# A change to a kernel

A Trainium2 kernel in raw Bass. Each change is traced through the code before it is run; then its result is given, and at the end why.

## The inputs

The reference program's inputs, by name, type and shape:

~~~text
x: float32 [8, 512, 256]
ctx_1024: float32 [8, 512, 256]
mask_BxSxS2_if1: int32 [8, 512, 512]
L0_ffn_gate_w: float32 [8, 256]
L0_ffn_gate_up_proj: float32 [8, 2048, 256]
L0_ffn_down_proj: float32 [8, 256, 1024]
L1_xattn_Wq: float32 [256, 256]
L1_xattn_bq: float32 [256]
L1_xattn_Wk: float32 [256, 256]
L1_xattn_bk: float32 [256]
L1_xattn_Wv: float32 [256, 256]
L1_xattn_bv: float32 [256]
L1_xattn_Wo: float32 [256, 256]
L1_xattn_bo: float32 [256]
L1_ffn_Wq: float32 [256, 512]
L1_ffn_Wkv: float32 [256, 1024]
L1_ffn_Ws: float32 [256, 8]
L1_ffn_Wo: float32 [8, 64, 256]
L1_ffn_bo: float32 [8, 256]
~~~

## The kernel

This version passes the check below. Parts that the changes do not touch are left out, as marked.

~~~python
from contextlib import ExitStack
import concourse.bass as bass
from concourse import mybir
ALU = mybir.AluOpType
ACT = mybir.ActivationFunctionType
AX = mybir.AxisListType
F32 = mybir.dt.float32
BF16 = mybir.dt.bfloat16
F32R = mybir.dt.float32r
I32 = mybir.dt.int32
U32 = mybir.dt.uint32
P = 128
B, S, D = 8, 512, 256
KC = D // P
TB = S // P
NT = B * TB
E, F = 8, 1024
FC = F // P
TOPK = 2
XT = 2 * P
MAXT = NT * TOPK * P // XT + E - 1
CAP = NT * P + XT
EPS = 1e-5
HEADS, DK = 16, 16
G, HG = 4, 4
SH, SDK, STOP = 8, 64, 3
# ... lines 27 to 30 left out
    def sb(self, name, shape, dt=F32):
        return self.ctx.enter_context(self.nc.sbuf_tensor(f"{self.tag}_{name}", shape, dt))
    def ps(self, name, shape, dt=F32):
        return self.ctx.enter_context(self.nc.psum_tensor(f"{self.tag}_{name}", shape, dt))
    def sem(self, name):
        self.sems.append(self.ctx.enter_context(self.nc.semaphore(f"{self.tag}_{name}")))
        return self.sems[-1]
def constants(nc, ident, before, ones, iota8):
    with ExitStack() as ctx:
        m = Names(nc, ctx, "const")
        filled, done = m.sem("filled"), m.sem("done")
        block = ctx.enter_context(nc.Block())
        @block.gpsimd
        def _(pool):
            pool.memset(ident[:, :], 0.0).then_inc(filled, 1)
            pool.memset(before[:, :], 0.0).then_inc(filled, 1)
            pool.memset(ones[:, :], 1.0).then_inc(done, 1)
            for e in range(E):
                pool.memset(iota8[:, e:e + 1], float(e)).then_inc(done, 1)
            pool.wait_ge(filled, 2)
            pool.affine_select(out=ident[:, :], in_=ident[:, :], compare_op=ALU.not_equal, fill=1.0,
                               base=0, pattern=[[-1, P]], channel_multiplier=1).then_inc(done, 1)
            pool.affine_select(out=before[:, :], in_=before[:, :], compare_op=ALU.is_ge, fill=1.0,
                               base=0, pattern=[[-1, P]], channel_multiplier=1).then_inc(done, 1)
            pool.wait_ge(done, E + 3)
# ... lines 56 to 63 left out
def feature_attention(nc, io, x_in, ctxT_in, x, stats, ident, k_d, v_d):
    with ExitStack() as ctx:
# ... lines 66 to 79 left out
        at = m.sb("at", [P, 2, KC, S])
# ... lines 81 to 107 left out
        def _(sp):
# ... lines 109 to 111 left out
            for w, name in ((wk, "wkT"), (wv, "wvT")):
                sp.dma_start(w[:, :, :], io[name].rearrange("(c p) n -> p c n", p=P)).then_inc(kv_w_in, 16)
            sp.dma_start(bk[:, :], io["bk"].rearrange("(c p) -> p c", p=P), allow_slow_non_contiguous=True).then_inc(kv_w_in, 16)
# ... lines 115 to 215 left out
        def _(dve):
# ... lines 217 to 230 left out
            def normalise(tile):
                for i in range(TB):
                    t = tile + i
                    dve.tensor_scalar(xn[:, i, :], x[:, bass.ds(t, 1), :], mv[:, bass.ds(t, 1), 0],
                                      rstd[:, bass.ds(t, 1)], ALU.subtract, ALU.mult).then_inc(xn_ready, 1)
# ... lines 236 to 259 left out
            def attend(b, par):
# ... lines 261 to 263 left out
                for c in range(KC):
                    dve.scalar_tensor_tensor(out=at[:, par, c, :], in0=ex[:, c, :], scalar=rsum[:, c:c + 1],
                                             in1=ctxT[:, c, bass.ds(b * S, S)], op0=ALU.mult, op1=ALU.mult).then_inc(at_ready, 1)
            def add(b, par):
                dve.wait_ge(att_ready, b + 1)
                dve.tensor_tensor(x[:, bass.ds(b * TB, TB), :], att[par][:, :, :], x[:, bass.ds(b * TB, TB), :], ALU.add).then_inc(x_added, 1)
                dve.wait_ge(x_added, b + 3)
                for i in range(TB):
                    dve.bn_stats(stats[:, bass.ds(b * TB + i, 1), :], x[:, bass.ds(b * TB + i, 1), :]).then_inc(st2_done, 1)
# ... lines 273 to 282 left out
def load_expert(queue, io, e, raw, w_in):
    queue.dma_start(raw[0][:, :, :], io["gateupT"][e].rearrange("(c p) f -> p c f", p=P)).then_inc(w_in, 16)
    queue.dma_start(raw[1][:, :, :], io["downT"][e].rearrange("(c p) d -> p c d", p=P)).then_inc(w_in, 16)
def split_expert(pool, e, raw, parts, ones, w_in, loads, heads_done, w_ready):
# ... lines 287 to 290 left out
    pool.wait_ge(w_in, 32 * loads)
# ... lines 292 to 299 left out
def route(nc, io, rows, outs, x, stats, ident, before, ones, iota8, xn, weight, place, tile_at, row_base, raw, parts, w_in, heads_done, w_ready):
    with ExitStack() as ctx:
# ... lines 302 to 341 left out
        step, piece_ready = m.sem("step"), m.sem("piece_ready")
# ... lines 343 to 349 left out
        def _(sp):
            sp.dma_start(gateT[:, :, :], io["gateT"].rearrange("(c p) e -> p c e", p=P)).then_inc(gate_in, 16)
            load_expert(sp, io, 0, raw, w_in)
            sp.wait_ge(zero_set, 1)
            sp.dma_start(outs[NT * TOPK * P:MAXT * XT, :].rearrange("(p r) d -> p r d", p=P),
                         zeros[:, 0:D].rearrange("p (a d) -> p a d", a=1).to_broadcast([P, MAXT * XT // P - NT * TOPK, D])).then_inc(spare_zeroed, 16)
# ... lines 356 to 358 left out
            for e in range(E):
                at = sp.value_load(pad_at[0:1, e:e + 1], min_val=0, max_val=(E - 1) * CAP + NT * P)
                sp.dma_start(rows[bass.ds(at, XT), :].rearrange("(p r) d -> p (r d)", p=P), zeros[:, :]).then_inc(padded, 16)
# ... lines 362 to 364 left out
        def _(pe):
# ... lines 366 to 373 left out
            def ranks(g):
# ... lines 375 to 383 left out
                pe.matmul(out[:, :, :], ones[:, :], cum[:, g:g + 1, :].to_broadcast([P, TB, E]), start=False, stop=True).then_inc(rank_ready, 1)
# ... lines 385 to 401 left out
        def _(act):
# ... lines 403 to 405 left out
            for t in range(NT):
# ... lines 407 to 410 left out
                if t >= 2 * TB and t % 2 == 0:
                    i = (t - 2 * TB) // 2
                    w, part = pieces[i]
                    if i == 0:
                        act.wait_ge(w_in, 32)
# ... lines 416 to 419 left out
        def _(pool):
# ... lines 421 to 427 left out
            pool.wait_ge(scattered, 16 * NT * TOPK)
        @block.vector
        def _(dve):
            n = [0]
            def then(ins):
                n[0] += 1
                ins.then_inc(step, 1)
                dve.wait_ge(step, n[0])
# ... lines 436 to 457 left out
            def count(g):
# ... lines 459 to 524 left out
def experts(nc, io, rows, outs, ident, ones, tile_at, row_base, bias, flag, raw, parts, w_in, w_more, heads_done, w_ready, done_sems):
    with ExitStack() as ctx:
# ... lines 527 to 555 left out
        def _(sp):
            for e in range(E):
                base = sp.value_load(row_base[0:1, e:e + 1], min_val=0, max_val=(E - 1) * CAP)
                with sp.Fori(bound(sp, e), bound(sp, e + 1)) as g:
                    sp.wait_ge(xtp_ready, g + 1)
                    sp.dma_start(xin[:, :, :], rows[bass.ds(sp.snap(g * XT + base), XT), :].rearrange("(h p) d -> p h d", p=P)).then_inc(x_in, 16)
# ... lines 562 to 573 left out
        def _(pe):
# ... lines 575 to 582 left out
            for e in range(E):
                pe.wait_ge(w_ready, e + 1)
                with pe.Fori(bound(pe, e), bound(pe, e + 1)) as g:
                    pe.wait_ge(xl_ready, g + 1)
                    for q in range(Q):
                        if q >= 2:
                            pe.wait_ge(h_ready, g * Q + (q - 1))
                        for w, out, done in ((0, gp[q % 2], g_ready), (F, up[q % 2], u_ready)):
# ... lines 591 to 598 left out
                            last.then_inc(done, 1)
# ... lines 600 to 616 left out
        def _(act):
# ... lines 618 to 621 left out
            act.dma_start(outs[0:P, 0:P], y[:, 0, 0:P]).then_inc(stored, 16)
# ... lines 623 to 626 left out
            tiles = bound(act, E)
            with act.Fori(0, tiles) as g:
                act.wait_ge(made_ready, g + 1)
                piece = (g % PIECES) * (2 * P)
                act.dma_start(raw_m[:, :, :], io["masks"][bass.ds(piece, 2 * P), :].rearrange("(h p) n -> p h n", p=P)).then_inc(raw_in, 16)
# ... lines 632 to 645 left out
                act.dma_start(outs[bass.ts(g, XT), :].rearrange("(h p) d -> p h d", p=P), y[:, :, :]).then_inc(stored, 16)
                act.wait_ge(made_ready, g + 2)
                act.dma_start(bias[bass.ds(piece, 2 * P), :].rearrange("(h p) n -> p h n", p=P), made[:, :, :]).then_inc(bias_stored, 16)
            act.wait_ge(stored, tiles * 16 + 16)
            act.wait_ge(bias_stored, tiles * 16 + 16)
            act.copy(y[:, 0, 0:1], ident[:, 0:1])
        @block.vector
        def _(dve):
# ... lines 654 to 678 left out
            tiles = bound(dve, E)
            dve.wait_ge(least_ready, tiles + 1)
# ... lines 681 to 683 left out
def cross_attention(nc, io, outs, x, weight, place, ident, ones, bias, flag, q_d, k_d, v_d, weights, w_in, s_weights, s_wo):
    with ExitStack() as ctx:
        m = Names(nc, ctx, "ca")
        HALF, RM = P // 2, 3 * DK
        wq, wo, bq, bv, bo = (weights[n] for n in ("wq", "wo", "bq", "bv", "bo"))
        ident16, tiny16 = m.sb("ident16", [P, P], BF16), m.sb("tiny16", [P, P], BF16)
# ... lines 690 to 696 stand in the diff
        nb, nbT = m.sb("nb", [P, 2, TB, S], BF16), m.sb("nbT", [P, 3, TB, S], BF16)
        rv = m.sb("rv", [P, S])
        qf = m.sb("qf", [P, KC, S])
        qp = m.sb("qp", [P, 2, KC, S], F32R)
        q_stack = [m.sb(f"q_stack{g}", [P, HG // 2, S], F32R) for g in range(G)]
        k_stack = [m.sb(f"k_stack{g}", [P, HG // 2, S], F32R) for g in range(G)]
        tick = m.sb("tick", [P, 1])
        s_raw = dict(zip(s_weights, [got[0][:, i * KC:(i + 1) * KC, :, :].rearrange("p t j d -> p t (j d)") for i in range(2)]
# ... lines 705 to 707 left out
        mfull, mrow = m.sb("mfull", [HG * TB, P]), m.sb("mrow", [HG * TB, 2, P], F32R)
        pr = m.sb("pr", [P, 2, HG, S])
        vw = m.sb("vw", [P, G, TB, HG, 32])
        avs, rec = m.sb("avs", [P, S]), m.sb("rec", [P, TB, HG])
        on = m.sb("on", [P, TB, D])
        outT = m.sb("outT", [P, KC, S])
        na = [m.ps(f"na{i}", [P, 2, S]) for i in range(2)]
        st = [m.ps(f"st{i}", [P, S]) for i in range(2)]
# ... lines 716 to 722 stand in the diff
        qp_ready = m.sem("qp_ready")
        q_head, q_stored, half_stored = m.sem("q_head"), m.sem("q_stored"), [m.sem(f"half_stored{c}") for c in range(KC)]
        vw_in = [m.sem(f"vw_in{g}") for g in range(G)]
        stack_in = [m.sem(f"stack_in{g}") for g in range(G)]
        na_full, max_done, st_full, exp_done = m.sem("na_full"), m.sem("max_done"), m.sem("st_full"), m.sem("exp_done")
        mh_ready, ml_ready, m_in = m.sem("mh_ready"), m.sem("ml_ready"), m.sem("m_in")
        av_done, av_free = m.sem("av_done"), m.sem("av_free")
        rec_ready, bo_added = m.sem("rec_ready"), m.sem("bo_added")
        misc_full, misc_free = m.sem("misc_full"), m.sem("misc_free")
# ... lines 732 to 745 stand in the diff
        def jobs_at(g, r):
            return [(n, j[0]) for n, j in enumerate(JOBS) if j[1:] == (g, r)]
        def number(name):
# ... lines 749 to 754 stand in the diff
                sp.dma_start(nb[:, par, :, :], bias[bass.ds(b * S, S), :].rearrange("(t p) n -> p t n", p=P)).then_inc(nb_in, 16)
            def load_bias_T(b, par):
                sp.dma_start(nbT[:, par, :, :], bias[bass.ds(b * S + B * S, S), :].rearrange("(t p) n -> p t n", p=P)).then_inc(nbT_in, 16)
            def store_half(c):
                sp.wait_ge(qp_ready, c + 1)
                sp.dma_start(q_d[0:2 * D, :].rearrange("(r c p) n -> p r c n", r=2, p=P)[:, :, c, :], qp[:, :, c, :].bitcast(F32)).then_inc(half_stored[c], 16)
            def store_q(b):
                sp.wait_ge(qp_ready, b * KC + KC)
                sp.dma_start(q_d[bass.ds(b * 2 * D, 2 * D), :].rearrange("(r c p) n -> p r c n", r=2, p=P),
                             qp[:, :, :, :].bitcast(F32)).then_inc(q_stored, 16)
            def rows_of(dram, b, r, j, g):
                return dram[bass.ds(b * 2 * D + r * D + g * HG * DK, HG * DK), :].rearrange("(i j d) n -> j d i n", j=2, d=DK)[j]
            def load_k(g, b):
                for j in range(2):
                    for r in range(3):
                        lo = j * HALF + r * DK
                        sp.dma_start(k_stack[g][lo:lo + DK, :, :].bitcast(F32), rows_of(k_d, b, r // 2, j, g)).then_inc(stack_in[g], 16)
                    lo = j * HALF + RM
                    sp.dma_start(q_stack[g][lo:lo + 2, :, :].bitcast(F32),
                                 zrow[:, :].rearrange("p (a n) -> p a n", a=1).to_broadcast([2, HG // 2, S])).then_inc(stack_in[g], 16)
            def load_q(g, b):
                for j in range(2):
                    for r in range(3):
                        lo = j * HALF + r * DK
                        sp.dma_start(q_stack[g][lo:lo + DK, :, :].bitcast(F32), rows_of(q_d, b, r % 2, j, g)).then_inc(stack_in[g], 16)
# ... lines 780 to 800 stand in the diff
            store_q(1)
            sp.wait_ge(added, 3 * TB)
            for n in s_weights:
                sp.dma_start(s_raw[n][:, :, :], io[n].rearrange("(c p) n -> p c n", p=P)).then_inc(sw_in, 16)
            sp.dma_start(s_wo[:, :, :], io["sWo"].rearrange("(c p) n -> p c n", p=P)).then_inc(sw_in, 16)
            with sp.Fori(0, B) as b:
# ... lines 807 to 809 left out
                load_bias((b + 1) % B, (b + 1) % 2)
                load_bias_T((b + 2) % B, (b + 2) % 3)
                for g in range(G):
# ... lines 813 to 816 left out
                    load_q(g, (b + 1) % B)
                    if g < G - 1:
                        sp.wait_ge(av_done, b * G * TB + (g * TB + 2 * TB))
# ... lines 820 to 826 stand in the diff
            sp.wait_ge(nbT_in, 16 * (B + 2))
            sp.wait_ge(m_in, 64 * (B * G + 1))
            sp.wait_ge(sw_in, 16 * 4)
        @block.tensor
        def _(pe):
# ... lines 832 to 834 left out
            def max_rows(n, a, par):
                bank_free(n)
                pe.wait_ge(max_done, a * RUNS + RUNS + 2)
                pe.transpose(misc[0:HG * TB, 0:P], negmax[:, par, :, :, :].rearrange("p j i t -> p (j i t)"), ident[:, :]).then_inc(misc_full, 1)
            def output(n, c):
                bank_free(n)
                for t in range(2):
                    tok = (2 * c + t) * P
                    for i in range(KC):
                        last = pe.matmul(misc[:, t * D:(t + 1) * D], outT[:, i, tok:tok + P], wo[:, i, :], start=(i == 0), stop=(i == KC - 1))
# ... lines 845 to 856 left out
            def prepare(n, name, b):
                bank_free(n)
                c = int(name[-1]) if name[-1].isdigit() else 0
                if name == "bo":
                    pe.wait_ge(bvb_ready, KC)
                    for i in range(KC):
                        last = pe.matmul(misc[:, 0:D], bvb[:, i, :], wo[:, i, :], start=(i == 0), stop=(i == KC - 1))
                elif name == "rv":
# ... lines 865 to 867 left out
                elif name[0] == "x":
# ... lines 869 to 871 left out
                else:
                    for i in range(KC):
                        last = pe.matmul(misc[:, :], wq[:, i, c * P:(c + 1) * P], xT[:, i, :], start=(i == 0), stop=(i == KC - 1))
                last.then_inc(misc_full, 1)
            def score_a(g, b, s, a, masked):
# ... lines 877 to 883 stand in the diff
                    pe.wait_ge(max_done, a * RUNS + r + 1)
                if masked:
                    pe.matmul(na[r % 2][:, i, :], ident16[:, :], nb[:, b % 2, t, :], start=True, stop=False)
                last = pe.matmul(na[r % 2][:, i, :], q_stack[g][rows, i, t * P:(t + 1) * P], k_stack[g][rows, i, :],
# ... lines 888 to 890 left out
            def score_b(g, b, s, u, masked):
                t, i, j = s // HG, s % 2, s // 2 % 2
                rows = slice(j * HALF, (j + 1) * HALF)
# ... lines 894 to 898 left out
                pe.matmul(st[i][:, :], k_stack[g][rows, i, t * P:(t + 1) * P], q_stack[g][rows, i, :],
                          start=not masked, stop=True).then_inc(st_full, 1)
            def values(g, t):
                for h in range(HG):
# ... lines 903 to 905 left out
            def all_units(masked):
                for g in range(2):
                    for r in range(RUNS):
                        for s in (2 * r, 2 * r + 1):
                            score_a(g, 0, s, g, masked)
                        for n, (name, b, spot) in enumerate(FIRST):
                            if spot == g * RUNS + r:
# ... lines 913 to 916 left out
                with pe.Fori(0, B) as b:
                    for g in range(G):
                        u = b * G + g
                        for r in range(RUNS):
# ... lines 921 to 927 left out
                            elif r % 2 == 0:
                                pe.wait_ge(exp_done, u * SLOTS + (HG * t + HG + 2))
# ... lines 930 to 933 left out
                            for n, name in jobs_at(g, r):
# ... lines 935 to 937 left out
                                elif name[0] == "n":
                                    queries(job, u)
                                elif name[0] == "t":
                                    features(job, int(name[1]))
                                elif name[0] == "o":
# ... lines 943 to 956 stand in the diff
            with pe.Else():
                all_units(False)
            pe.wait_ge(exp_done, B * G * SLOTS + 2)
            values(G - 1, TB - 1)
            for n, name in enumerate(LAST, B * nj + nf):
                if name[0] == "n":
                    queries(n, B * G)
                elif name[0] == "t":
# ... lines 965 to 968 left out
        def _(act):
            def load_k(g):
                for j in range(2):
                    for r in range(3):
                        lo = j * HALF + r * DK
                        act.dma_start(k_stack[g][lo:lo + DK, :, :].bitcast(F32),
                                      k_d[r // 2 * D + g * HG * DK:r // 2 * D + (g + 1) * HG * DK, :].rearrange("(i j d) n -> j d i n", j=2, d=DK)[j]).then_inc(stack_in[g], 16)
                    lo = j * HALF + RM
                    act.dma_start(q_stack[g][lo:lo + 2, :, :].bitcast(F32),
                                  zrow[:, :].rearrange("p (a n) -> p a n", a=1).to_broadcast([2, HG // 2, S])).then_inc(stack_in[g], 16)
            def evacuate(n, name, b):
                c = int(name[-1]) if name != "m" else 0
                act.wait_ge(misc_full, n + 1)
                if name == "m":
                    act.copy(mfull[:, :], misc[0:HG * TB, 0:P]).then_inc(misc_free, 1)
                elif name[0] == "t":
                    act.copy(outT[:, c, :], misc[:, :]).then_inc(misc_free, 1)
                else:
                    act.copy(xT[:, c, :], misc[:, :]).then_inc(misc_free, 1)
            def take(u, n):
                act.wait_ge(av_done, u * TB + TB)
                act.wait_ge(misc_full, n)
                act.copy(avs[:, :], av[:, :]).then_inc(av_free, 1)
            for g in range(G):
# ... lines 993 to 1003 stand in the diff
            with act.Fori(0, B) as b:
                for g in range(G):
                    u = b * G + g
                    for r in range(RUNS):
                        for s in (2 * r, 2 * r + 1):
                            act.wait_ge(st_full, u * SLOTS + s + 1)
                            if s % HG == 0:
                                act.wait_ge(av_done, u * TB + s // HG + 3)
                            act.activation(pr[:, s // HG % 2, s % HG, :], st[s % 2][:, :], ACT.Exp, scale=DK ** -0.5).then_inc(exp_done, 1)
                        for n, name in jobs_at(g, r):
                            if name[0] in "xmt":
                                evacuate(b * nj + (nf + n), name, b + 2)
# ... lines 1016 to 1018 left out
            for n, name in enumerate(LAST, B * nj + nf):
                if name[0] == "t":
                    evacuate(n, name, B)
        @block.gpsimd
        def _(pool):
# ... lines 1024 to 1026 left out
                pool.wait_ge(ve_ready, b + 1)
                pool.tensor_tensor(wk1[:, 0, :], wk1[:, 2, :], wk1[:, 4, :], ALU.pow).then_inc(rs_step, 1)
            def split_q(c, n, b):
                pool.wait_ge(misc_free, n + 1)
                if isinstance(b, int):
                    if b == 1:
                        pool.wait_ge(half_stored[c], 16)
                else:
                    pool.wait_ge(q_stored, b * 16 - 16)
                pool.tensor_tensor(qp[:, 0, c, :].rearrange("p (t n) -> p t n", n=P), qf[:, c, :].rearrange("p (t n) -> p t n", n=P),
                                   ones[:, :].rearrange("p (a n) -> p a n", a=1).to_broadcast([P, TB, P]), ALU.mult).then_inc(q_head, 1)
                pool.wait_ge(q_head, b * KC + c + 1)
                pool.tensor_tensor(qp[:, 1, c, :], qf[:, c, :], qp[:, 0, c, :].bitcast(F32), ALU.subtract).then_inc(qp_ready, 1)
            def split_rows(n, g, a):
# ... lines 1041 to 1043 left out
                pool.tensor_tensor(mrow[:, 0, :], mfull[:, :], ones[0:HG * TB, :], ALU.mult).then_inc(mh_ready, 1)
# ... lines 1045 to 1047 left out
                pool.tensor_tensor(tick[:, :], ones[:, 0:1], ones[:, 0:1], ALU.mult)
                for r in range(2):
                    for j in range(2):
                        row = j * HALF + RM + r
                        pool.dma_start(q_stack[g][row:row + 1, :, :].bitcast(F32).rearrange("a i (t n) -> a (i t) n", n=P),
                                       mrow[j * 2 * TB:(j + 1) * 2 * TB, r, :].bitcast(F32)).then_inc(m_in, 16)
            def add_bias(b):
# ... lines 1055 to 1076 stand in the diff
            for c in range(KC):
                split_q(c, first(f"q{c}", 1), 1)
            root(2)
            def units(b, more):
                for g in range(G):
                    u = b * G + g
                    split_rows(b * nj + (nf + [n for n, j in enumerate(JOBS) if j[0] == "m"][g]), (g + 1) % G, u + 1)
                    if more and g == 0:
                        pool.wait_ge(added, b * TB + AHEAD * TB)
# ... lines 1086 to 1092 stand in the diff
                        root(b + AHEAD)
                    if g >= 2:
                        split_q(g - 2, b * nj + (nf + number(f"q{g - 2}")), b + 2)
            with pool.Fori(0, B - AHEAD) as b:
                units(b, True)
            with pool.Fori(B - AHEAD, B) as b:
                units(b, False)
            pool.wait_ge(sw_in, 16 * 4)
            for n in s_weights:
                pool.tensor_tensor(s_weights[n][:, 0, :, :].rearrange("p c (t n) -> p (c t) n", n=P), s_raw[n][:, :, :].rearrange("p c (t n) -> p (c t) n", n=P),
                                   ones[:, :].rearrange("p (a n) -> p a n", a=1).to_broadcast([P, KC * SH * SDK // P, P]), ALU.mult).then_inc(swh_ready, 1)
            for i, n in enumerate(s_weights):
                pool.wait_ge(swh_ready, i + 1)
                pool.tensor_tensor(s_weights[n][:, 1, :, :], s_raw[n][:, :, :], s_weights[n][:, 0, :, :].bitcast(F32), ALU.subtract).then_inc(swl_ready, 1)
            pool.wait_ge(swl_ready, 3)
        @block.vector
# ... lines 1109 to 1120 stand in the diff
                                                 in1=x[:, one(t), :], op0=ALU.mult, op1=ALU.add).then_inc(added if step else first_in, 1)
# ... lines 1122 to 1133 stand in the diff
                dve.wait_ge(rs_step, b * 5 + 1)
                dve.tensor_tensor(z, y, y, ALU.mult).then_inc(rs_step, 1)
                dve.wait_ge(rs_step, b * 5 + 2)
                dve.tensor_tensor(z, wk1[:, 2, :], z, ALU.mult).then_inc(rs_step, 1)
# ... lines 1138 to 1141 left out
            def normalise(b, mean_b, tiles=range(TB), last=False):
                for i in tiles:
# ... lines 1144 to 1150 left out
            def evacuate(n, name, b, a, bx, bx_free=None):
                dve.wait_ge(misc_full, n + 1)
                c = int(name[-1]) if name[-1].isdigit() else 0
                if name == "bo":
                    dve.tensor_tensor(bo[:, :], misc[:, 0:D], bo[:, :], ALU.add).then_inc(misc_free, 1)
                elif name == "rv":
                    dve.tensor_scalar(rv[:, :], misc[:, :], 0.5 - S, None, ALU.is_gt).then_inc(misc_free, 1)
                elif name[0] == "q":
                    if not (isinstance(b, int) and b == 0):
                        dve.wait_ge(qp_ready, b * KC)
                    dve.scalar_tensor_tensor(out=qf[:, c, :], in0=misc[:, :], scalar=bq[:, c:c + 1], in1=rv[:, :],
                                             op0=ALU.add, op1=ALU.mult).then_inc(misc_free, 1)
                elif name[0] == "n":
                    heads = misc[:, :].rearrange("p (t h r) -> p t h r", t=TB, r=32)
                    dve.reciprocal(rec[:, :, :], heads[:, :, :, DK]).then_inc(rec_ready, 1)
                    dve.wait_ge(rec_ready, a)
                    dve.tensor_tensor(on[:, :, (c - 1) % G * HG * DK:((c - 1) % G + 1) * HG * DK].rearrange("p t (h d) -> p t h d", d=DK),
                                      heads[:, :, :, 0:DK],
                                      rec[:, :, :].rearrange("p t (h a) -> p t h a", a=1).to_broadcast([P, TB, HG, DK]),
                                      ALU.mult).then_inc(misc_free, 1)
                else:
                    dve.wait_ge(bo_added, bx_free)
                    t = bx * TB + 2 * c
                    dve.tensor_tensor(x[:, bass.ds(t, 2), :], misc[:, :].rearrange("p (t n) -> p t n", t=2),
                                      x[:, bass.ds(t, 2), :], ALU.add).then_inc(misc_free, 1)
# ... lines 1176 to 1185 left out
            dve.wait_ge(max_done, 2)
            dve.wait_ge(exp_done, 2)
            dve.memset(pr[:, :, :, :], 1.0).then_inc(set_late, 1)
# ... lines 1189 to 1204 stand in the diff
            normalise(1, 1)
            spread = {(1, 0): (0, (0, 1)), (1, 1): (0, (2, 3)), (1, 2): (1, (0, 1)), (1, 3): (1, (2, 3)), (1, 4): (2, (0, 1)), (1, 5): (2, (2, 3)), (1, 6): (3, range(TB))}
            for g in range(2):
                for r in range(RUNS):
                    maximum(g, r, g)
                    for n, (name, b, spot) in enumerate(FIRST):
# ... lines 1211 to 1217 stand in the diff
                         (2, 2): (1, (0,)), (2, 4): (1, (1,)), (2, 6): (1, (2,)), (2, 7): (1, (3,)),
                         (3, 0): (2, (0, 1)), (3, 2): (2, (2, 3)), (3, 4): (3, range(TB))}
                norms = {(0, 0): 0, (0, 1): 1, (0, 2): 2, (0, 4): 3}
                for g in range(G):
                    u = b * G + g
                    for r in range(RUNS):
                        maximum(g + 2, r, u + 2)
                        for n, name in jobs_at(g, r):
                            if name[0] not in "xmt":
                                evacuate(b * nj + (nf + n), name, b + 2, u + 1, (b + (B - 1)) % B, b + 1)
                        if more and (g, r) == (0, 0):
                            dve.tensor_copy(pick[:, :, :], place[:, :, bass.ds((b + AHEAD) * TB, TB)]).then_inc(picked, 1)
                        if (g, r) in norms:
                            normalise(b + 2, (b + 2) % B, (norms[g, r],), not more)
                        if more and (g, r) in steps:
                            absorb(b + AHEAD, *steps[g, r], 1, b * (16 * TOPK * TB) + 2 * 16 * TOPK * TB)
                        if more and (g, r) == (3, 6):
                            deviation(b + AHEAD)
            with dve.Fori(0, B - AHEAD) as b:
                units(b, True)
            with dve.Fori(B - AHEAD, B) as b:
                units(b, False)
            for n, name in enumerate(LAST, B * nj + nf):
                if name[0] != "t":
                    evacuate(n, name, None, B * G + 1, B - 1, B + 1)
            dve.wait_ge(misc_free, B * nj + nf + len(LAST))
def self_attention(nc, io, x, mv, rstd, ident, ones, iota8, xT_d, gT_d, weights, wo, bo3):
    with ExitStack() as ctx:
        m = Names(nc, ctx, "sa")
        C = SH // 2
# ... lines 1248 to 1253 left out
        q1, q2, k1, k2 = ([m.sb(f"{n}_{c}", [P, 2, S], F32R) for c in range(C)] for n in ("q1", "q2", "k1", "k2"))
# ... lines 1255 to 1266 left out
        tick, tock = m.sb("tick", [P, 1]), m.sb("tock", [P, 1])
# ... lines 1268 to 1280 left out
        bo, boh, bol = spare[32:32 + SH, 0:D], spare[32:32 + SH, D:2 * D].bitcast(F32R), spare[32:32 + SH, 2 * D:3 * D].bitcast(F32R)
# ... lines 1282 to 1290 left out
        stack_in = [m.sem(f"stack_in{c}") for c in range(C)]
# ... lines 1292 to 1300 left out
        lg_ready, sig_ready, step, gate_ready, gtp_ready, gs_ready = (
            m.sem(n) for n in ("lg_ready", "sig_ready", "step", "gate_ready", "gtp_ready", "gs_ready"))
# ... lines 1303 to 1308 left out
        LOAD = 16 * 13
# ... lines 1310 to 1315 left out
        FIRST = ["q", "k"] * 3 + ["v0a", "m", "v0b"]
# ... lines 1317 to 1320 left out
        GROUPS = ((0, 2), (2, B))
        HALF = NT // 2
# ... lines 1323 to 1330 left out
        def _(sp):
            def load_x(n):
                sp.dma_start(xT[:, :, :, :].bitcast(F32), xT_d.rearrange("(r c p) n -> p r c n", r=2, p=P)[:, :, :, bass.ds(n, S)]).then_inc(xT_in, 16)
            def load_gates(dst, b, done):
                sp.dma_start(dst[0:2 * SH, :].bitcast(F32), gT_d[0:2 * SH, bass.ds(b * S, S)]).then_inc(done, 16)
                sp.dma_start(dst[2 * SH:3 * SH, :].bitcast(F32), gT_d[0:SH, bass.ds(b * S, S)]).then_inc(done, 16)
            def stack(c, pairs, src):
                for dst, lo, name in pairs:
                    for h in range(2):
                        sp.dma_start(dst[c][lo:lo + H, h, :].bitcast(F32), src[name][h * H:(h + 1) * H, :].bitcast(F32)).then_inc(stack_in[c], 16)
            def load_stacks(c, nq, src):
                sp.wait_ge(misc_free, nq + 1)
                stack(c, ((q1, 0, "qh"), (q1, H, "ql"), (q2, 0, "qh")), src)
                sp.dma_start(q2[c][H:H + 2, :, :].bitcast(F32), zrow[:, :].rearrange("p (a n) -> p a n", a=1).to_broadcast([2, 2, S])).then_inc(stack_in[c], 16)
                sp.wait_ge(misc_free, nq + 2)
                stack(c, ((k1, 0, "kh"), (k1, H, "kh"), (k2, 0, "kl")), src)
            sp.dma_start(ws[:, :, :], io["sWs"].rearrange("(c p) e -> p c e", p=P)).then_inc(ws_in, 16)
            sp.dma_start(bo, io["sbo"]).then_inc(bo_in, 16)
# ... lines 1349 to 1355 left out
            for lo, half in ((0, boh), (SH, boh), (2 * SH, bol)):
                sp.dma_start(bo3[lo:lo + SH, :].bitcast(F32), half.bitcast(F32)).then_inc(bo_put, 16)
# ... lines 1358 to 1365 left out
            sp.wait_ge(stack_in[1], LOAD)
# ... lines 1367 to 1371 left out
            with sp.Fori(0, B) as b:
                for g in range(C):
# ... lines 1374 to 1381 left out
                    if g == 2:
                        sp.dma_start(out[:, bass.ds(((b + (B - 1)) % B) * TB, TB), :], x[:, bass.ds(((b + (B - 1)) % B) * TB, TB), :]).then_inc(out_done, 16)
# ... lines 1384 to 1390 left out
            for c in range(C):
                sp.wait_ge(stack_in[c], LOAD * (B + 1 if c < 3 else B))
# ... lines 1393 to 1397 left out
        def _(pe):
# ... lines 1399 to 1405 left out
            def project(n, name, c, b):
                bank_free(n)
                if name[0] == "v":
                    c0, lo = int(name[1]), "ab".index(name[2]) * 2
# ... lines 1410 to 1445 left out
            def score_a(c, b, s, a):
                h, t = s // TB, s % TB
                if s == 0:
                    pe.wait_ge(stack_in[c], b * LOAD + LOAD)
# ... lines 1450 to 1559 left out
        def _(act):
# ... lines 1561 to 1565 left out
            def v_out(n, name):
                c0, lo = int(name[1]), "ab".index(name[2]) * 2
# ... lines 1568 to 1604 left out
            act.copy(boh, bo).then_inc(boh_ready, 1)
            def take_logits(n):
                act.wait_ge(lg_ready, (n + 1) * B // 2)
                act.activation(sig[:, n * HALF:(n + 1) * HALF, :], lg[:, n * HALF:(n + 1) * HALF, :], ACT.Exp, scale=-1.0).then_inc(sig_ready, 1)
# ... lines 1609 to 1661 left out
        def _(pool):
# ... lines 1663 to 1673 left out
            def root(group):
                lo, hi = GROUPS[group][0] * TB, GROUPS[group][1] * TB
                pool.wait_ge(mv_ready, hi)
                pool.tensor_tensor(wk1[:, 2, lo:hi], mv[:, lo:hi, 1], wk1[:, 3, lo:hi], ALU.add).then_inc(ve_ready, 1)
                pool.wait_ge(ve_ready, group + 1)
                pool.tensor_tensor(wk1[:, 0, lo:hi], wk1[:, 2, lo:hi], wk1[:, 4, lo:hi], ALU.pow).then_inc(rs_step, 1)
# ... lines 1680 to 1701 left out
            pool.tensor_tensor(bol, bo, boh.bitcast(F32), ALU.subtract).then_inc(bol_ready, 1)
# ... lines 1703 to 1731 left out
        def _(dve):
# ... lines 1733 to 1746 left out
            def gate(n, u):
# ... lines 1748 to 1752 left out
                dve.memset(tick[:, :], 0.0).then_inc(misc_free, 1)
            def add(n, i, b):
                dve.wait_ge(misc_full, n + 1)
                t = b * TB + 2 * i
                tiles = x[:, t:t + 2, :] if isinstance(b, int) else x[:, bass.ds(t, 2), :]
                dve.tensor_tensor(tiles, misc[:, :].rearrange("p (t n) -> p t n", t=2), tiles, ALU.add).then_inc(misc_free, 1)
            dve.memset(wk1[:, 3, :], EPS).then_inc(wk_set, 1)
            dve.memset(wk1[:, 4, :], -0.5).then_inc(wk_set, 1)
            count = [0]
            def then(ins):
                count[0] += 1
                ins.then_inc(step, 1)
                dve.wait_ge(step, count[0])
# ... lines 1766 to 1771 left out
            def deviation(group):
                lo, hi = GROUPS[group][0] * TB, GROUPS[group][1] * TB
# ... lines 1774 to 1777 left out
                dve.tensor_tensor(z, wk1[:, 2, lo:hi], z, ALU.mult).then_inc(rs_step, 1)
# ... lines 1779 to 1781 left out
                dve.tensor_tensor(rstd[:, lo:hi], y, z, ALU.mult).then_inc(rs_step, 1)
# ... lines 1783 to 1871 left out
def build(nc, io):
    with ExitStack() as ctx:
        m = Names(nc, ctx, "all")
        ident, before, ones = m.sb("ident", [P, P]), m.sb("before", [P, P]), m.sb("ones", [P, P])
# ... lines 1876 to 1884 left out
        outs = nc.dram_tensor("expert_outs", (MAXT * XT, D), F32).ap()
# ... lines 1886 to 1893 left out
        with ExitStack() as c2:
# ... lines 1895 to 1898 left out
            w_in, w_more, heads_done, w_ready = w.sem("w_in"), w.sem("w_more"), w.sem("heads_done"), w.sem("w_ready")
# ... lines 1900 to 1903 left out
        with ExitStack() as c2:
          s = Names(nc, c2, "self")
          s_weights = {n: s.sb(n, [P, 2, KC, SH * SDK], F32R) for n in ("sWq", "sWk", "sWv")}
          s_wo, bo3 = s.sb("wo", [P, SH * SDK // P, D]), s.sb("bo3", [P, D], F32R)
          with ExitStack() as c3:
            w = Names(nc, c3, "cross")
            weights = {"wq": w.sb("wq", [P, KC, D]), "wo": w.sb("wo", [P, KC, D]), "bq": w.sb("bq", [P, KC]), "bv": w.sb("bv", [P, KC]), "bo": w.sb("bo", [P, D])}
            cross_attention(nc, io, outs, x, weight, place, ident, ones, bias, flag, q_d, k_d, v_d, weights, w.sem("w_in"), s_weights, s_wo)
# ... lines 1912 to 1931 left out
def kernel(**inputs):
# ... lines 1933 to 1937 left out
    io = {name: nc.dram_tensor(name, v.shape, mybir.dt.from_np(v.dtype), kind="ExternalInput").ap() for name, v in arrays.items()}
    io["out"] = nc.dram_tensor("out", (B * S, D), F32, kind="ExternalOutput").ap()
# ... lines 1940 to 1942 left out
~~~

## The check

Each version is built for the chip and then run in the instruction-level simulator with its race detector on. The run must end, and the outputs must be finite and agree with the reference within bounds. A version can fail by a data race, a semaphore race, a deadlock, NaN or inf, wrong values, a read of memory that it has not written, or a refusal by the build. The simulator fills memory that was never written with NaN and refuses most reads of bytes that still belong to an earlier tile. The race detector takes semaphore waits and drains, with what follows from them, as order. Queue order serves between TensorE's matmuls and transposes, except in the row-tile case below; on another engine it does not order a compute instruction's write after an earlier compute instruction's read, whatever the distance. It also counts as data races, when nothing orders them, two engines on one PSUM bank and 32-partition quadrant, reads included; two matmuls from different row tiles of one tiling mode into one bank and quadrant; and two Pool instructions in which different Q7 cores both read or both write the same 16 partitions, the cores being counted from each operand's start partition. A wait on an engine's compute instruction covers its earlier compute instructions. Most reads of SBUF or PSUM bytes last written under another tensor's name are refused, padding included.

## Change 1, to the kernel above

~~~diff
--- before.py
+++ after.py
@@ -690,7 +690,7 @@
         bvb = m.sb("bvb", [P, KC, P])
         tock = m.sb("tock", [P, 1])
         pick = m.sb("pick", [P, TOPK, TB], U32)
-        ptick, dtick = m.sb("ptick", [P, 3]), m.sb("dtick", [P, 6])
+        ptick, dtick = m.sb("ptick", [P, 3]), m.sb("dtick", [P, 6 + 2 * TB])
         got = [m.sb(f"got{i}", [P, TB, TOPK, D]) for i in range(2)]
         st6, mv, rstd, wk1 = m.sb("st6", [P, TB, 6]), m.sb("mv", [P, TB, 2]), m.sb("rstd", [P, TB]), m.sb("wk1", [P, 5, TB])
         xn, xT = m.sb("xn", [P, TB, D]), m.sb("xT", [P, KC, S])
@@ -716,7 +716,7 @@
         av, misc = m.ps("av", [P, S]), m.ps("misc", [P, S])
         set_up, set_late, bvb_ready = m.sem("set_up"), m.sem("set_late"), m.sem("bvb_ready")
         picked, ve_ready, wk_set = m.sem("picked"), m.sem("ve_ready"), m.sem("wk_set")
-        gathered = [m.sem(f"gathered{i}") for i in range(2)]
+        gathered, tile_in, wq_in = [m.sem(f"gathered{i}") for i in range(2)], [m.sem(f"tile_in{i}") for i in range(TB)], m.sem("wq_in")
         first_in, added, st_ready, mv_ready, rs_step = (m.sem(n) for n in ("first_in", "added", "st_ready", "mv_ready", "rs_step"))
         nb_in, nbT_in = m.sem("nb_in"), m.sem("nbT_in")
         xn_ready = m.sem("xn_ready")
@@ -732,14 +732,14 @@
         sw_in, swh_ready, swl_ready = m.sem("sw_in"), m.sem("swh_ready"), m.sem("swl_ready")
         block = ctx.enter_context(nc.Block())
         SETUP = 3 + 2 * G
-        LOAD = 16 * 14
+        LOAD, LOAD0 = 16 * 14, 16 * 20
         SLOTS, RUNS = TB * HG, TB * HG // 2
         JOBS = [("m", 0, 0), ("n0", 0, 3), ("t0", 0, 5), ("xT0", 0, 6), ("t1", 0, 7),
                 ("m", 1, 0), ("xT1", 1, 1), ("n1", 1, 3), ("o0", 1, 5), ("rv", 1, 7),
                 ("m", 2, 0), ("o1", 2, 1), ("n2", 2, 3), ("q0", 2, 5),
                 ("m", 3, 0), ("n3", 3, 3), ("q1", 3, 5)]
         LAST = ["n0", "t0", "t1", "o0", "o1"]
-        FIRST = [("xT0", 0, None), ("xT1", 0, None), ("rv", 0, None), ("q0", 0, None), ("q1", 0, None), ("bo", 0, 0), ("xT0", 1, 2), ("xT1", 1, 3),
+        FIRST = [("rv", 0, None), ("xT0", 0, None), ("xT1", 0, None), ("q0", 0, None), ("q1", 0, None), ("bo", 0, 0), ("xT0", 1, 2), ("xT1", 1, 3),
                  ("rv", 1, 5), ("m", 0, 7), ("q0", 1, 10), ("q1", 1, 12)]
         AHEAD = 3
         nj, nf = len(JOBS), len(FIRST)
@@ -749,6 +749,12 @@
             return next(n for n, j in enumerate(JOBS) if j[0] == name)
         def first(name, b):
             return next(n for n, j in enumerate(FIRST) if j[:2] == (name, b))
+        def send_q(queue, g, i):
+            for j in range(2):
+                src = g % 2 * HG * DK + (2 * i + j) * DK
+                for r in range(3):
+                    lo = j * HALF + r * DK
+                    queue.dma_start(q_stack[g][lo:lo + DK, i, :].bitcast(F32), qp[src:src + DK, r % 2, g // 2, :].bitcast(F32)).then_inc(stack_in[g], 16)
         @block.sync
         def _(sp):
             def load_bias(b, par):
@@ -780,21 +786,22 @@
             def load_v(g, b):
                 n = TB * HG * 32
                 sp.dma_start(vw[:, g, :, :, :].rearrange("p t h d -> p (t h d)"), v_d[bass.ds(b * P, P), g * n:(g + 1) * n]).then_inc(vw_in[g], 16)
-            for name in ("wq", "wo"):
-                sp.dma_start(weights[name][:, :, :], io[name + "T"].rearrange("(c p) n -> p c n", p=P)).then_inc(w_in, 16)
-            for name in ("bq", "bv"):
-                sp.dma_start(weights[name][:, :], io[name].rearrange("(c p) -> p c", p=P), allow_slow_non_contiguous=True).then_inc(w_in, 16)
-            sp.dma_start(bo[:, :], io["bo"].rearrange("(a n) -> a n", a=1).to_broadcast([P, D])).then_inc(w_in, 16)
             load_bias_T(0, 0)
-            load_bias(0, 0)
+            sp.dma_start(wq[:, :, :], io["wqT"].rearrange("(c p) n -> p c n", p=P)).then_inc(wq_in, 16)
+            sp.dma_start(bq[:, :], io["bq"].rearrange("(c p) -> p c", p=P), allow_slow_non_contiguous=True).then_inc(wq_in, 16)
             sp.wait_ge(set_up, SETUP)
+            sp.wait_ge(tile_in[TB - 1], 16 * TOPK)
             for g in range(2):
                 load_k(g, 0)
+            sp.dma_start(bv[:, :], io["bv"].rearrange("(c p) -> p c", p=P), allow_slow_non_contiguous=True).then_inc(w_in, 16)
+            sp.dma_start(bo[:, :], io["bo"].rearrange("(a n) -> a n", a=1).to_broadcast([P, D])).then_inc(w_in, 16)
+            sp.dma_start(wo[:, :, :], io["woT"].rearrange("(c p) n -> p c n", p=P)).then_inc(w_in, 16)
+            load_bias(0, 0)
             for c in range(KC):
+                sp.wait_ge(qp_ready, c + 1)
+                for g in range(2 * c, 2 * c + 2):
+                    send_q(sp, g, 0)
                 store_half(c)
-                sp.wait_ge(half_stored[c], 16)
-                for g in range(2 * c, 2 * c + 2):
-                    load_q(g, 0)
             load_bias_T(1, 1)
             for g in range(G - 1):
                 load_v(g, 0)
@@ -820,7 +827,7 @@
                         load_v(g, (b + 1) % B)
                 store_q(b + 2)
             for g in range(G):
-                sp.wait_ge(stack_in[g], (B + 1) * LOAD)
+                sp.wait_ge(stack_in[g], B * LOAD + LOAD0)
                 sp.wait_ge(vw_in[g], 16 * (B + 1 if g < G - 1 else B))
             sp.wait_ge(q_stored, 16 * (B + 1))
             sp.wait_ge(nb_in, 16 * (B + 1))
@@ -877,7 +884,7 @@
                 r, t, i, j = s // 2, s // HG, s % 2, 1 - s // 2 % 2
                 rows = slice(j * HALF, (j + 1) * HALF)
                 if s == 0:
-                    pe.wait_ge(stack_in[g], b * LOAD + LOAD)
+                    pe.wait_ge(stack_in[g], b * LOAD + LOAD0)
                     if masked:
                         pe.wait_ge(nb_in, b * 16 + 16)
                 if i == 0:
@@ -943,14 +950,16 @@
                                     output(job, int(name[1]))
                                 else:
                                     prepare(job, name, b + 2)
-            pe.wait_ge(w_in, 16 * 5)
             pe.wait_ge(set_up, SETUP)
             for n, (name, b, spot) in enumerate(FIRST):
                 if spot is None:
+                    if name == "q0":
+                        pe.wait_ge(wq_in, 32)
                     prepare(n, name, b)
             pe.wait_ge(set_late, 3)
             for t in range(TB - 1):
                 values(G - 1, t)
+            pe.wait_ge(w_in, 16 * 3)
             flagged = pe.value_load(flag[0:1, 0:1], min_val=0, max_val=1)
             with pe.If(flagged > 0):
                 all_units(True)
@@ -993,11 +1002,18 @@
                 act.activation(q_stack[g][:, :, :].rearrange("p i (t n) -> p (i t) n", n=P),
                                ones[:, :].rearrange("p (a n) -> p a n", a=1).to_broadcast([P, 2 * TB, P]), ACT.Copy, scale=0.0).then_inc(set_up, 1)
             act.wait_ge(set_up, SETUP)
+            act.wait_ge(tile_in[TB - 1], 16 * TOPK)
             for g in range(2, G):
                 load_k(g)
-            act.wait_ge(w_in, 16 * 5)
             for n, (name, b, spot) in enumerate(FIRST):
-                if name[0] in "xm":
+                if name[0] in "xm" and spot is None:
+                    evacuate(n, name, b)
+            for g in range(G):
+                if g % 2 == 0:
+                    act.wait_ge(qp_ready, g // 2 + 1)
+                send_q(act, g, 1)
+            for n, (name, b, spot) in enumerate(FIRST):
+                if name[0] in "xm" and spot is not None:
                     evacuate(n, name, b)
             act.wait_ge(set_late, 3)
             act.activation(tock[:, :], ident[:, 0:1], ACT.Exp)
@@ -1055,22 +1071,23 @@
                 pool.wait_ge(xn_ready, b * TB + TB)
                 pool.tensor_tensor(x[:, bass.ds(b * TB, TB), :], x[:, bass.ds(b * TB, TB), :],
                                    bo[:, :].rearrange("p (a n) -> p a n", a=1).to_broadcast([P, TB, D]), ALU.add).then_inc(bo_added, 1)
-            def gather(b, tile, i):
+            def gather(b, tile, done, i):
                 for j in range(TOPK):
                     at = place[:, j, b * TB + tile:b * TB + tile + 1] if isinstance(b, int) else pick[:, j, tile:tile + 1]
-                    pool.indirect_dma_start(got[i][:, tile, j, :], None, outs, bass.IndirectOffsetOnAxis(ap=at, axis=0)).then_inc(gathered[i], 16)
-            for b in range(2):
-                for tile in range(TB):
-                    gather(b, tile, b)
+                    pool.indirect_dma_start(got[i][:, tile, j, :], None, outs, bass.IndirectOffsetOnAxis(ap=at, axis=0)).then_inc(done, 16)
+            for tile in range(TB):
+                gather(0, tile, tile_in[tile], 0)
             pool.wait_ge(wk_set, 2)
             root(0)
+            for tile in range(TB):
+                gather(1, tile, gathered[1], 1)
             for c in range(KC):
                 split_q(c, first(f"q{c}", 0), 0)
             root(1)
             pool.wait_ge(added, TB)
             pool.tensor_tensor(ptick[:, 1:2], ones[:, 0:1], ones[:, 0:1], ALU.mult)
             for tile in range(TB):
-                gather(2, tile, 0)
+                gather(2, tile, gathered[0], 0)
             pool.wait_ge(set_late, 3)
             pool.tensor_tensor(ptick[:, 2:3], ones[:, 0:1], ones[:, 0:1], ALU.mult)
             split_rows(first("m", 0), 0, 0)
@@ -1086,7 +1103,7 @@
                         pool.wait_ge(picked, b + 1)
                         pool.tensor_tensor(ptick[:, 0:1], ones[:, 0:1], ones[:, 0:1], ALU.mult)
                         for tile in range(TB):
-                            gather(b + AHEAD, tile, 1)
+                            gather(b + AHEAD, tile, gathered[1], 1)
                     if g == 1:
                         add_bias(b)
                     if more and g == 3:
@@ -1109,12 +1126,14 @@
         def _(dve):
             def one(t):
                 return slice(t, t + 1) if isinstance(t, int) else bass.ds(t, 1)
-            def absorb(b, step, tiles, i, count):
+            def absorb(b, step, tiles, i, count, done=None, tick=0):
                 for tile in tiles:
                     t = b * TB + tile
                     if step < 2:
                         if step:
                             dve.wait_ge(first_in, t + 1)
+                        elif done is not None:
+                            dve.wait_ge(done, count)
                         elif tile == 0:
                             dve.wait_ge(gathered[i], count)
                         dve.scalar_tensor_tensor(out=x[:, one(t), :], in0=got[i][:, tile, step, :], scalar=weight[:, step, one(t)],
@@ -1122,12 +1141,12 @@
                     elif step == 2:
                         if tile == tiles[0]:
                             dve.wait_ge(added, t + len(tiles))
-                            dve.memset(dtick[:, tile // 2:tile // 2 + 1], 0.0)
+                            dve.memset(dtick[:, tick + tile // 2:tick + tile // 2 + 1] if not tick else dtick[:, tick + tile:tick + tile + 1], 0.0)
                         dve.bn_stats(st6[:, tile, :], x[:, one(t), :]).then_inc(st_ready, 1)
                     else:
                         if tile == tiles[0]:
                             dve.wait_ge(st_ready, t + len(tiles))
-                            dve.memset(dtick[:, 2:3], 0.0)
+                            dve.memset(dtick[:, 2:3] if not tick else dtick[:, tick + TB + tile:tick + TB + tile + 1], 0.0)
                         dve.bn_aggr(mv[:, tile, :], st6[:, tile, :]).then_inc(mv_ready, 1)
             def deviation(b):
                 y, z = wk1[:, 0, :], wk1[:, 1, :]
@@ -1189,16 +1208,19 @@
             dve.memset(vw[:, G - 1, :, :, 0:DK], 0.0).then_inc(set_late, 1)
             dve.memset(vw[:, G - 1, :, :, DK:32], 1.0).then_inc(set_late, 1)
             dve.memset(on[:, :, :], 0.0).then_inc(bo_added, 1)
-            for step in range(4):
-                absorb(0, step, range(TB), 0, 16 * TOPK * TB)
+            evacuate(0, "rv", 0, None, None)
+            for tile in range(TB):
+                for step in range(4):
+                    absorb(0, step, (tile,), 0, 16 * TOPK, tile_in[tile], 6)
             deviation(0)
             normalise(0, 0)
-            dve.wait_ge(w_in, 16 * 5)
+            dve.wait_ge(wq_in, 32)
+            for n, (name, b, spot) in enumerate(FIRST):
+                if spot is None and name[0] == "q":
+                    evacuate(n, name, b, None, None)
+            dve.wait_ge(w_in, 16 * 3)
             for c in range(KC):
                 dve.tensor_copy(bvb[:, c, :], bv[:, c:c + 1].to_broadcast([P, P])).then_inc(bvb_ready, 1)
-            for n, (name, b, spot) in enumerate(FIRST):
-                if spot is None and name[0] != "x":
-                    evacuate(n, name, b, None, None)
             for step in range(4):
                 absorb(1, step, range(TB), 1, 16 * TOPK * TB)
             deviation(1)
@@ -1211,7 +1233,7 @@
                         if spot == g * RUNS + r and name[0] not in "xm":
                             evacuate(n, name, b, None, None)
                     if (g, r) in spread:
-                        absorb(2, *spread[g, r], 0, 2 * 16 * TOPK * TB)
+                        absorb(2, *spread[g, r], 0, 16 * TOPK * TB)
             deviation(2)
             def units(b, more):
                 steps = {(1, 4): (0, (0,)), (1, 6): (0, (1,)), (1, 7): (0, (2,)), (2, 0): (0, (3,)),
~~~

### Trace

1. The hunks, in order.
- `dtick` grows from 6 to `6 + 2 * TB` = 14 columns.
- Semaphores `tile_in[0..3]` and `wq_in` are added.
- `LOAD0 = 16 * 20` is added, and `rv` moves to the head of `FIRST`.
- `send_q` copies `qp` (SBUF) to `q_stack[g][.., i, ..]`, counting on `stack_in[g]`.
- SP: weight loads are split over `wq_in` and `w_in`. `load_k` waits for `tile_in[3]`. `send_q(sp, g, 0)` replaces the reload from `q_d`, and the `half_stored` wait goes.
- The final SP wait and the one in `score_a` use `LOAD0`.
- PE: the `w_in` wait moves later, and q0 waits for `wq_in`.
- ACT: `tile_in` wait, then `send_q(act, g, 1)` for four groups between the two xT evacuations.
- Pool: `gather` takes a semaphore, and block 1 is gathered after `root(0)`.
- DVE: `absorb` goes tile by tile for block 0, and the rv, q and bvb work is reordered.

2. Does `LOAD0` match the increments? `load_k` makes 2 x (3 + 1) = 8 DMAs. Each `send_q` makes 2 x 3 = 6, with SP sending i=0 and ACT i=1. So 8 + 12 = 20 DMAs give 320 = `LOAD0`. A later block adds 8 + 6 = 14, so `b * LOAD + LOAD0` is exact for b = 0, 1 and 7, and `B * LOAD + LOAD0` at the end.

3. Does `send_q` move the right rows? The old `rows_of` took row g*64 + (2i+j)*16 of the 256. With c = g//2, the partition is (g%2)*64 + (2i+j)*16, which is `src`. For g=3, i=1, j=1 this is 64 + 48 = 112, ending at 128. The `r % 2` sequence 0, 1, 0 agrees with `load_q`. Destination rows j*64 to j*64+47 stay clear of the zero rows at j*64+48. Both sides are [16, 512].

4. Is the source written first? `split_q` increments `qp_ready` after the subtraction, which itself waits for `q_head`. SP waits `qp_ready, c + 1`. ACT waits `g // 2 + 1`, so 1 for g=0,1 and 2 for g=2,3. The zero fill of `q_stack` is covered by `set_up` on both issuers. This closes for the reads' start.

5. Are the gather counts right? Each `tile_in[tile]` gets two DMAs, 32, and DVE waits `16 * TOPK` = 32, the full count. `gathered[1]` reaches 128 for block 1, then 256 for block 3, matching `b * 128 + 256` at b=0. `gathered[0]` now has only block 2, matching `16 * TOPK * TB` = 128. Overwriting `got[0]` waits `added, TB`, after the step 1 reads.

6. `absorb` for block 0: the step 1 wait `first_in, t + 1` is met tile by tile, and step 2 waits `added, t + 1`. The tick columns are 6..9 and 10..13, inside 14. They closed with the enlarged `dtick`.

7. Could the new order deadlock? Job 0 is rv, which DVE evacuates before block 0. xT0 and xT1 go to ACT, then q0 and q1 to DVE after `normalise(0, 0)`. ACT blocks on `qp_ready` only after both xT evacuations. Pool reaches `split_q` after `root(0)` and the block 1 gathers. SP issues bv, bo and wo before its own `qp_ready` wait, so DVE's `w_in, 48` is reachable. No cycle appears in the printed lines. `rv` is read by q only after `misc_full` for q0, which follows rv's `misc_free`.

8. Weights: `wq` and `bq` both count on `wq_in`, and PE and DVE wait 32. `bv`, `bo`, `wo` make 48, and PE waits for it before `all_units`, where "bo" runs.

9. Does anything still read `q_d` for block 0? In the main loop at b=7, `load_q(g, (b + 1) % B)` reads it. Pool waits `half_stored[c]` before block 1's `split_q`, and SP's `store_q(1)` waits on the resulting `qp_ready`, so that read is ordered after the store.

10. When may `qp` be overwritten? Before the change the only block 0 DMA reader of `qp[:, :, c, :]` was `store_half(c)`, and `pool.wait_ge(half_stored[c], 16)` guarded it. Now twelve `send_q` DMAs from SP and twelve from ACT also read each c, counting only on `stack_in`. Is there a wait on `stack_in` ahead of `split_q(c, first(f"q{c}", 1), 1)`?

11. Take c=0, groups 0 and 1. Job ("q0", 1, 10) is prepared by PE at g=1, r=2. By then `score_a` has waited `stack_in[0]` and `stack_in[1]` at 320. The chain PE, `misc_full`, DVE, `misc_free`, Pool carries that order, so c=0 is safe.

12. Take c=1, groups 2 and 3. Job ("q1", 1, 12) runs at g=1, r=4. `all_units` scores only `for g in range(2)` before the main loop, so no printed line has waited `stack_in[2]` or `stack_in[3]` yet. Pool then passes `misc_free` and `half_stored[1]` and writes `qp[:, 0, 1, :]`.

13. Does `half_stored[1]` cover the sends? SP issues its own before `store_half(1)`. ACT's `send_q(act, 2, 1)` and `send_q(act, 3, 1)` are on another issuer altogether, and `store_half` on SP says nothing of them. ACT afterwards evacuates xT for block 1 without waiting for their completion, so its `misc_free` increments carry only the issue.

14. Other waits of Pool on the path include `added`, `set_late`, `q_head`, and those in `split_rows`, of which three lines are left out. That call is for group 0. DVE's q evacuation adds `qp_ready, b * KC`, which is Pool's own. None printed depends on `stack_in[2]` or `[3]`. ACT's DMA reads from `qp[0:128, .., 1, :]` and Pool's write of the same bytes are therefore unordered.

15. Weighing: the counts, row map, gather split and order of jobs hold. The exposed place is the reuse of `qp` half c=1 by block 1 while the copies for groups 2 and 3 lack a completion wait. In time the copies probably finish early, so values would likely be right, but a detector that does not take timing as order should report it. The forecast is a data race on `qp`, with a hidden wait as the only doubt.

Verdict before the run: it fails with a data race (chance of passing: 13 in 100).

### Result

The version failed with a data race.

~~~text
RaceCondition: Single-core race (core 0)
WRITE(ca_qp) without proper synchronization with prior op READ(ca_qp) that updates ca_stack_in2 to 208, but this WRITE only waited on ca_stack_in2 >= 48. The prior op is SDMA packets on HWDGE queue of Activation (qActDynamicHW) engines 0,1,2,3,4,5,6,7,8,9,10,11,12,13,14,15 (#134 on engine 0).
Prior Instruction I-7008 : ACT DMACopy out=[dt.float32@ca_q_stack2_set+33280:[[1024, 16], [1, 512]]] in=[dt.float32@ca_qp_set+66048:[[2048, 16], [1, 512]]] queue=qActDynamicHW mode=Copy oob_is_err=True cce_op=AluOpType.bypass single_packet=False ant_dge_precooked=False  update:S[ca_stack_in2]+=16
Current Instruction I-7534 :  PL TensorTensor wait:S[ca_half_stored1]>=16 out=[dt.float32r@ca_qp_set+512:[[2048, 128], [1, 512]]] in=[dt.float32@ca_qf_set+512:[[1024, 128], [1, 512]], dt.float32@all_ones_set:[[128, 128], [0, 4], [1, 128]]] op=AluOpType.mult  update:S[ca_q_head]++1
~~~

## Trying a fix

Steps 12 to 14 found it. Offset 66048 is partition 32 of half c=1, the source of `send_q(act, 2, 1)`; it takes `ca_stack_in2` to 208. Pool's write, offset 512, waits only `half_stored[1]`. It must wait `LOAD0` on both groups of the half.

~~~diff
--- before.py
+++ after.py
@@ -1048,4 +1048,6 @@
                     if b == 1:
                         pool.wait_ge(half_stored[c], 16)
+                        for g in range(2 * c, 2 * c + 2):
+                            pool.wait_ge(stack_in[g], LOAD0)
                 else:
                     pool.wait_ge(q_stored, b * 16 - 16)
~~~

All 20 DMAs per group are counted before Pool overwrites the half. None depends on block 1's split, since SP and ACT wait only for block 0's `qp_ready`, so no deadlock should arise. Later loads on `stack_in[g]` likely follow PE's wait for 320, so the new wait should cause no semaphore race. The main risk is a second fault hidden in the reordered prologue or in left-out lines. Chance of passing: 83 in 100.

The patched version passed the check.

The pass confirms that Pool's waits for `LOAD0` on `stack_in[g]` order block 1's writes after every `send_q` read; the patched version was not run on a chip. It cures the fault. The waits also count the `load_k` copies, which do not read `qp` but share the semaphore. The waits for groups 0 and 1 were not tested alone and repeat step 11's order. ACT could instead wait for `LOAD0` on groups 2 and 3 before evacuating block 1's xT; this was not run. The forecast's "likely" rests on left-out lines.

## Why change 1 failed

The deciding rule is in the Trainium skill's DMA page: the ordering a kernel author has is the completion semaphore, whose full count shows that its DMA has finished, and completion is not even FIFO per issuing engine. The reported read belongs to a copy that ACT issued and that counts on `stack_in[2]`; `half_stored[1]` counts only SP's store. Before the change `half_stored[c]` was enough, because `store_half(c)` was the only block 0 DMA reader of that half of `qp`. On a chip a late copy could pick up block 1's queries; no chip run shows it.

The trace in hindsight. Steps 12 and 13 decided it. False in step 14, without bearing on the verdict: "of which three lines are left out"; the listing leaves out six lines of `split_rows`, 1041 to 1043 and 1045 to 1047. Step 14 rested partly on those left-out lines; the message settles that doubt, since the write knew `ca_stack_in2` only to 48. Step 11's claim that c=0 is safe agrees with the report naming group 2, though the report gives one pair only. The patched version waits for all four groups, so its pass does not test that claim.

To carry over. When a change adds DMA readers of a buffer that is later overwritten, check that the overwrite is ordered after each new reader's full completion count, not just after the old reader's semaphore.
